# A change to a kernel

A Trainium2 kernel in raw Bass. Each change is traced through the code before it is run; then its result is given, and at the end why.

## The inputs

The reference program's inputs, by name, type and shape:

~~~text
x: float32 [32, 128, 128]
ctx_1024: float32 [32, 77, 128]
L0_xattn_Wq: float32 [128, 128]
L0_xattn_bq: float32 [128]
L0_xattn_Wk: float32 [128, 128]
L0_xattn_bk: float32 [128]
L0_xattn_Wv: float32 [128, 128]
L0_xattn_bv: float32 [128]
L0_xattn_Wo: float32 [128, 128]
L0_xattn_bo: float32 [128]
L0_ffn_Wg: float32 [8, 128]
L0_ffn_W1: float32 [8, 256, 128]
L0_ffn_b1: float32 [8, 256]
L0_ffn_W2: float32 [8, 256, 128]
L0_ffn_b2: float32 [8, 256]
L0_ffn_W3: float32 [8, 128, 256]
L0_ffn_b3: float32 [8, 128]
L1_xattn_Wq: float32 [128, 128]
L1_xattn_bq: float32 [128]
L1_xattn_Wk: float32 [128, 128]
L1_xattn_bk: float32 [128]
L1_xattn_Wv: float32 [128, 128]
L1_xattn_bv: float32 [128]
L1_xattn_Wp: float32 [128, 128]
L1_xattn_bp: float32 [128]
L1_ffn_rW: float32 [128, 8]
L1_ffn_rb: float32 [8]
L1_ffn_W1: float32 [8, 128, 512]
L1_ffn_b1: float32 [8, 512]
L1_ffn_W2: float32 [8, 512, 128]
L1_ffn_b2: float32 [8, 128]
L1_ffn_sW1: float32 [2, 128, 512]
L1_ffn_sb1: float32 [2, 512]
L1_ffn_sW2: float32 [2, 512, 128]
L1_ffn_sb2: float32 [2, 128]
~~~

## The kernel

This version passes the check below. Parts that the changes do not touch are left out, as marked.

~~~python
import numpy as np
import concourse.bass as bass
from concourse import mybir
from contextlib import ExitStack
F32 = mybir.dt.float32
F32R = mybir.dt.float32r
BF16 = mybir.dt.bfloat16
F16 = mybir.dt.float16
I32 = mybir.dt.int32
ALU = mybir.AluOpType
ACT = mybir.ActivationFunctionType
AX = mybir.AxisListType
P = 128
NT = 32
NK = 77
H = 16
DH = P // H
HG = 4
NG = H // HG
E = 8
TOPK = 2
# ... lines 22 to 42 left out
GT = 4
NGRP = NT // GT
CT = GT
NCH = NT // CT
NPS = CT * TOPK
VM = 160
KVC = P + 2 * H
# ... lines 50 to 53 left out
K_ID = 0
K_TRI = K_ID + P
K_PAIR = K_TRI + P
K_SAME = K_PAIR + P
K_BD = K_SAME + P
K_H16 = K_BD + P
K_H4 = K_H16 + H
# ... lines 61 to 68 left out
def constants():
# ... lines 70 to 73 left out
    same = i[:, None] % E == i[None, :] % E
# ... lines 75 to 86 left out
def spread_constants():
    c = np.zeros((P, D_N), np.float32)
    k, f = np.arange(P), np.arange(P)
    for t in range(GT):
        for j in range(HG):
            at = (t * HG + j) * 32
            c[:, [at + t * HG + j, at + 16 + t * HG + j]] = 1.0
        src = 32 * (f // 32) + HG * t + f % 32 // DH
        c[:, D_X + t * P:D_X + (t + 1) * P] = k[:, None] == src[None, :]
    return c
def after(eng, sem, count):
    if isinstance(count, int) and count <= 0:
        return
# ... lines 100 to 112 stand in the diff
        sems = {}
        def S(name):
            if name not in sems:
                sems[name] = ctx.enter_context(nc.semaphore(name))
            return sems[name]
        def sb(name, shape, dt=F32):
            return ctx.enter_context(nc.sbuf_tensor(name, shape, dt))
        x_sb = sb("x_sb", [P, NT, P])
        xa = sb("xa", [P, NT, TOPK, ROW])
        ids = sb("ids", [P, NPAIR], I32)
        w_all = sb("w_all", [P, NWB * WMAX])
        w_blk = [w_all[:, i * WMAX:(i + 1) * WMAX] for i in range(NWB)]
# ... lines 125 to 133 stand in the diff
        pairm = sb("pairm", [P, P], BF16)
        same = sb("same", [P, P], BF16)
        ones_b = sb("ones_b", [P, 1], BF16)
        ones_row = sb("ones_row", [1, P])
        ident = cst[:, K_ID:K_TRI]
        kvm_all = sb("kvm_all", [P, NT * KVC])
        wide = [sb(f"wide{g}", [P, 512]) for g in range(NG)]
        smax = [sb(f"smax{i}", [P, 2 * HG]) for i in range(2)]
        sm = [sb(f"sm{i}", [P, 2 * HG, NK]) for i in range(2)]
        kf4 = sb("kf4", [P, GT * NK])
# ... lines 144 to 150 stand in the diff
        lg2 = sb("lg2", [P, CT, E])
        eqs = sb("eqs", [P, CT, E])
        top = sb("top", [P, TOPK, CT])
        first = sb("first", [P, TOPK, CT])
        oh = sb("oh", [P, NT, TOPK, E], BF16)
# ... lines 156 to 182 left out
        xeT_all = sb("xeT_all", [P, NT * P])
        hS = [sb(f"hS{i}", [P, GT * P]) for i in range(4)]
        yS = [sb(f"yS{i}", [P, GT * P]) for i in range(2)]
        ctx_all = xeT_all[:, 0:NT * NK]
# ... lines 187 to 192 left out
        xn0, xnT0, oT0, xeT0 = lent[0][:, 0:512], lent[0][:, 512:1024], lent[1][:, 0:512], lent[1][:, 512:1024]
        xn4, xnT4 = (hT[0][:, 2 * i:2 * i + 2, :].rearrange("p c n -> p (c n)") for i in range(2))
        oT4 = hT[1][:, 0:2, :].rearrange("p c n -> p (c n)")
# ... lines 196 to 205 left out
        pairs = [ctx.enter_context(nc.psum_tensor(f"pair{i}", [P, 1024], F32)) for i in range(2)]
        high = [ctx.enter_context(nc.psum_tensor(f"bank{i}", [P, 512], F32)) for i in range(4, 8)]
        bank = [p[:, i * 512:(i + 1) * 512] for p in pairs for i in range(2)] + high
        nums = pairs[1][:].rearrange("p (t c) -> p t c", t=GT)
# ... lines 210 to 212 left out
        def vm(u, t):
            at = (GT * (u % 2) + t) * HG * VM
            return w_all[0:NK, at:at + HG * VM]
        def rank_bank(l):
            return bank[6 + l]
        def chunk(w, c, n):
# ... lines 219 to 247 stand in the diff
                for k in range(ND):
                    r = E * PITCH + k * BLK
                    sp.dma_start(xs_dram[l][r:r + BLK, :], a["pads"][E + k]).then_inc(S("xs_padded"), 16)
            def routed(l):
# ... lines 252 to 265 left out
                def tail_rows(k):
                    r = sp.value_load(tail_i[0:1, k:k + 1], min_val=0, max_val=(E - 1) * PITCH + NTOK)
                    sp.dma_start(xs_dram[l][bass.ds(r, BLK), :], a["pads"][k]).then_inc(S("xs_padded"), 16)
                u0, u1 = l * NB, (l + 1) * NB
                sp.wait_ge(S("tails"), l + 1)
                for k in range(E):
                    tail_rows(k)
                sp.wait_ge(S("emap"), l + 1)
                for u in range(u0, u0 + 2):
                    block_weights(u)
                sp.wait_ge(S(f"rows{l}"), TOPK * 16 * NT)
                sp.wait_ge(S("xs_padded"), 16 * (2 * ND + (l + 1) * E))
# ... lines 278 to 286 left out
                for k in range(NYB):
                    sp.wait_ge(S(f"y_out{k}"), 2 * 16 * len(range(k, u1, NYB)))
# ... lines 289 to 298 left out
            def store(g):
                sp.wait_ge(S("x_final"), g + 1)
                sp.dma_start(out[g * GT:(g + 1) * GT].rearrange("b s d -> s b d"),
                             x_sb[:, g * GT:(g + 1) * GT, :]).then_inc(S("stored"), 16)
# ... lines 303 to 307 left out
            sp.wait_ge(S("stored"), 16 * NGRP)
        @block.gpsimd
        def _(pool):
            g = nc.gpsimd
            g.memset(half4[:], -0.5).then_inc(S("pool_const"), 1)
            g.memset(ebase[:], float(np.exp(1.0))).then_inc(S("pool_const"), 1)
# ... lines 314 to 324 stand in the diff
                ins.then_inc(S("pool_link"), 1)
# ... lines 326 to 331 stand in the diff
                g.tensor_scalar(nmr4[w][:], nmr4[w][:], -1.0, None, ALU.mult).then_inc(S(f"{name}_norm"), 1)
# ... lines 333 to 342 left out
            def attention0():
                def residual_bias(u):
                    pool.wait_ge(S("xn_ready0"), u + 1)
                    pool.wait_ge(S("bias0_ready"), 1)
# ... lines 347 to 349 left out
                def keys(u):
                    pool.wait_ge(S("kf_ready"), u + 1)
                    after(pool, S("s_done"), 2 * GT * (u - 1))
                    for t in range(GT):
                        last = g.tensor_tensor(kblk[u % 2][t].rearrange("p (h k) -> p h k", h=HG),
# ... lines 355 to 360 stand in the diff
                    if live(v + 1):
                        inverse_std(0, 0, "ln", v + 1)
# ... lines 363 to 366 left out
                    if v == 0:
                        pool.wait_ge(S("ids_in"), 16)
# ... lines 369 to 376 stand in the diff
                    if live(v - 3):
# ... lines 378 to 397 left out
            def results(l):
                for u in range(l * NB, (l + 1) * NB):
                    pool.wait_ge(S("y_ready"), u + 1)
                    for t in range(2):
                        g.indirect_dma_start(y_dram[l], bass.IndirectOffsetOnAxis(
                            ap=xr[u % NXR][:, t, P:P + 1].bitcast(I32), axis=0), ysb[u % NYB][:, t, :], None)\
# ... lines 404 to 407 left out
            results(1)
# ... lines 409 to 416 stand in the diff
                return s_.activation(dst, src, ACT.Identity, bias=nmr4[w][:, t:t + 1], scale=rstd4[w][:, t:t + 1])
            def keep_input(l, u):
                act.wait_ge(S("lne_norm"), NGRP * l + u + 1)
                for t in range(GT):
                    last = normed(1, t, xa[:, GT * u + t, :, 0:P],
                                  x_sb[:, GT * u + t, :].unsqueeze(1).to_broadcast([P, TOPK, P]))
                last.then_inc(S(f"xe_ready{l}"), 1)
            def norm_input(l, u, dst):
                act.wait_ge(S("ln_norm"), NGRP * l + u + 1)
                for t in range(GT):
# ... lines 427 to 435 stand in the diff
            def attention0():
                def exps(T, gs):
                    for gr in gs:
                        G = NG * T + gr
                        act.wait_ge(S("t_done"), G + 1)
                        after(act, S("pvd_done"), T - 1)
                        s_.activation(pT[T % 2][gr], bank[2 + gr % 2][0:NK, :], ACT.Exp, scale=SCALE)\
                            .then_inc(S("exp_done"), 1)
                def kept_turned(u):
                    act.wait_ge(S("xeT_done0"), u + 1)
                    copy_out(xeT0, bank[6][:]).then_inc(S("xeT_ready0"), 1)
                def input_turned(u):
                    act.wait_ge(S("xnT_done0"), u + 1)
                    copy_out(xnT0, bank[7][:]).then_inc(S("xnT_ready0"), 1)
                def expanded(u):
                    act.wait_ge(S("rdx_done"), u + 1)
                    copy_out(rdx[:], bank[6][:]).then_inc(S("rdx_ready"), 1)
# ... lines 453 to 457 left out
                def value_blocks(u):
                    act.wait_ge(S("v_done"), u + 1)
                    after(act, S("pvn_done"), GT * (u - 1))
                    at = GT * (u % 2) * HG * VM
# ... lines 462 to 464 left out
                def queries(u):
                    act.wait_ge(S("q_done0"), u + 1)
                    after(act, S("s_done"), 2 * GT * (u - 1))
                    s_.activation(qT4[u % 2][:], bank[7][:], ACT.Identity, bias=qk_col[:, 0:1])\
                        .then_inc(S("qT_ready"), 1)
                for T in range(-GT, NT + 2 * GT):
# ... lines 471 to 485 left out
                    if s == 1 and live(v + 1):
# ... lines 487 to 498 stand in the diff
                bcol = (B0, B1)[l]
# ... lines 500 to 528 left out
            def attention1():
# ... lines 530 to 537 left out
                def turned(done, dst, name, u):
                    act.wait_ge(S(done), u + 1)
                    copy_out(dst, bank[0][:]).then_inc(S(name), 1)
# ... lines 541 to 545 left out
                for u in range(-1, NGRP + 2):
# ... lines 547 to 567 left out
                    if live(u):
                        turned("oT_done1", oT4, "oT_ready1", u)
# ... lines 570 to 572 left out
            routed(1)
# ... lines 574 to 586 stand in the diff
                ins.then_inc(S("route"), 1)
                dve.wait_ge(S("route"), links[0])
            def choose(l, c, k):
                ts = slice(c * CT, (c + 1) * CT)
                def over_e(ap):
                    return ap.unsqueeze(2).to_broadcast([P, CT, E])
# ... lines 593 to 604 left out
                if k == 1:
                    after(dve, S("gexp"), NCH * l + c - 1)
                    v.tensor_tensor(delta[c % 2][:], top[:, 1, :], top[:, 0, :], ALU.subtract).then_inc(S("delta"), 1)
            def sums(l, c):
                n = NPS * E
                dve.wait_ge(S("colsum"), NCH * l + c + 1)
                v.tensor_copy(csum[0:n, c, :], rank_bank(l)[0:n, 0:1].to_broadcast([n, P])).then_inc(S("csum"), 1)
# ... lines 612 to 683 left out
            def shared_add(g):
                dve.wait_ge(S("sT_done"), g + 1)
                xg = x_sb[:, GT * g:GT * (g + 1), :].rearrange("p t d -> p (t d)")
                v.tensor_tensor(xg, xg, bank[7][:], ALU.add).then_inc(S("sx_added"), 1)
            def combine(l, g, c, done):
                dve.wait_ge(S(f"yg_in{l}{g % 2}"), 32 * (g // 2 + 1))
                xg = x_sb[:, GT * g:GT * (g + 1), :]
                v.tensor_tensor(xg, xg, yg[g % 2][:, c, :, :], ALU.add).then_inc(S(done), 1)
            def moments(l, w, name, u):
# ... lines 693 to 726 stand in the diff
                        .rearrange("q b (h k) -> q b h k", h=HG)
                def score_max(T, ab):
                    dve.wait_ge(S("s_done"), 2 * T + ab + 1)
                    link(v.reduce_max(smax[ab][:].rearrange("q (b h) -> q b h", b=2), score(ab), AX.X))
                def score_sub(T, ab):
                    after(dve, S("t_done"), NG * (T - 1) + 2 * ab + 2)
                    v.tensor_tensor(sm[ab][:].rearrange("q (b h) k -> q b h k", b=2), score(ab),
                                    smax[ab][:].rearrange("q (b h) -> q b h", b=2).unsqueeze(3)
                                    .to_broadcast([P, 2, HG, NK]), ALU.subtract).then_inc(S("s_sub"), 1)
                def tiles(u):
                    return x_sb[:, GT * u:GT * (u + 1), :]
                def inverse_sums(u):
                    dve.wait_ge(S("pvd_done"), GT * (u + 1))
                    v.reciprocal(rden[:], bank[5][:, 0:P]).then_inc(S("rden"), 1)
# ... lines 741 to 745 left out
                def output(u):
                    dve.wait_ge(S("rdx_ready"), u + 1)
                    v.tensor_tensor(oT0, bank[4][:], rdx[:], ALU.mult).then_inc(S("o_ready0"), 1)
# ... lines 749 to 754 left out
                def first_window(v_, s):
                    if s == 0 and live(v_ - 3):
                        slots(0, v_ - 3)
                    if s == 1 and live(v_ - 1):
# ... lines 759 to 782 stand in the diff
                        score_max(T, 0)
                        score_sub(T, 0)
                    first_window(v_, s)
                    if live(v_):
# ... lines 787 to 804 stand in the diff
            sbc = NSH * (B1 + NC1)
            link(v.tensor_tensor(sb2[:], w_sh[:, sbc:sbc + 1], w_sh[:, sbc + 1:sbc + 2], ALU.add))
            v.tensor_scalar(sb2[:], sb2[:], 1.0 / NSH, None, ALU.mult).then_inc(S("sb2_ready"), 1)
            def attention1():
                def over_d(ap):
                    return ap.unsqueeze(2).to_broadcast([P, GT * H, DH])
# ... lines 811 to 820 left out
                def query(u):
# ... lines 822 to 826 left out
                    v.tensor_tensor(heads(qb4), heads(qb4), over_d(fmax4[:]), ALU.subtract).then_inc(S("f_sub"), 1)
# ... lines 828 to 832 left out
                def output(u):
# ... lines 834 to 842 left out
                    v.tensor_tensor(o4, o4, e4, ALU.add).then_inc(S("o_ready1"), 1)
# ... lines 844 to 878 left out
            for g in range(NGRP):
# ... lines 880 to 882 left out
                combine(1, g, 1, "x_final")
# ... lines 884 to 892 stand in the diff
                return nc.tensor.transpose(out_, in_, ident)
            oh2 = oh[:].rearrange("p t c e -> p (t c e)")
            def column_sums(l, c):
# ... lines 896 to 898 left out
                one(rank_bank(l)[0:n, 0:1], oh2[:, c * n:(c + 1) * n], ones_b[:]).then_inc(S("colsum"), 1)
            def ranks(l, c):
# ... lines 901 to 904 left out
                mm(o_, tri[:], oh2[:, c * n:(c + 1) * n], start=True, stop=False)
                for k in range(c):
                    mm(o_, csum[0:n, k, :], same[0:n, 0:n], start=False, stop=False)
                mm(o_, csum[0:n, c, :], pairm[0:n, 0:n], start=False, stop=True).then_inc(S("ranks"), 1)
                if c == NCH - 1:
                    for k in range(NCH):
# ... lines 911 to 940 stand in the diff
                    return ap[:, t * P:(t + 1) * P]
# ... lines 942 to 945 left out
                def score(T, ab):
                    u, t = divmod(T, GT)
# ... lines 948 to 956 stand in the diff
                        last = one(bank[i][:, 0:HG * NK], tile(qT4[u % 2], t)[r, :], kblk[u % 2][t][r, :])
                    last.then_inc(S("s_done"), 1)
                def turns(T, gs):
                    for gr in gs:
# ... lines 961 to 968 stand in the diff
                def weighted(T):
                    u, t = divmod(T, GT)
                    pe.wait_ge(S("exp_done"), NG * (T + 1))
# ... lines 972 to 974 left out
                    for j in range(HG):
                        for gr in range(NG):
                            r = slice(32 * gr, 32 * gr + 32)
                            at = gr * VM + j * 32
# ... lines 979 to 981 left out
                def summed(T):
# ... lines 983 to 987 left out
                    for j in range(HG):
                        for gr in range(NG):
                            r = slice(32 * gr, 32 * gr + 32)
                            at = (t * HG + j) * 32
                            last = mm(bank[5][r, 0:P], dcst[0:NK, at:at + 32], tile(pT[T % 2][gr], j),
                                      start=(t == 0 and j == 0), stop=(t == GT - 1 and j == HG - 1))
                    last.then_inc(S("pvd_done"), 1)
# ... lines 995 to 1005 stand in the diff
                def kept_turned(u):
                    pe.wait_ge(S("xe_ready0"), u + 1)
                    after(pe, S("slots"), u)
                    for t in range(GT):
# ... lines 1010 to 1041 stand in the diff
                        score(T, 1)
                    if s == 1 and live(v - 2):
# ... lines 1044 to 1048 left out
                    if s == 2 and live(v + 1):
                        input_turned(v + 1)
# ... lines 1051 to 1056 stand in the diff
                        score(T + 1, 0)
                    if live(v):
                        turns(T, (2, 3))
                    if 0 < T <= NT and s == 1:
                        weighted(T - 1)
                    if 0 < T <= NT:
# ... lines 1063 to 1071 left out
                    if s == 2 and live(v + 1):
# ... lines 1073 to 1082 stand in the diff
                u0, u1 = l * NB, (l + 1) * NB
# ... lines 1084 to 1108 left out
                def turn_y(u):
                    pe.wait_ge(S("yT_ready"), u + 1)
                    after(pe, S("y_ready"), u)
                    if u == NB:
                        pe.wait_ge(S("sx_added"), NGRP)
# ... lines 1114 to 1117 left out
                for u in range(u0, u1 + 2):
# ... lines 1119 to 1124 left out
                    if u0 < u <= u1:
# ... lines 1126 to 1131 stand in the diff
                def tile(ap, t):
                    return ap[:, t * P:(t + 1) * P]
                def half(u, k):
                    i, down = divmod(16 * (u - 1) - 8 + k, 2)
                    if not down and 0 <= i < NC1S * NGRP:
# ... lines 1137 to 1139 left out
                def shared_up(i):
# ... lines 1141 to 1144 left out
                    one(bank[4 + i % 2][:], w_sh[:, s * B1 + c * P:s * B1 + (c + 1) * P],
                        xeT_all[:, g * GT * P:(g + 1) * GT * P]).then_inc(S("sup_done"), 1)
# ... lines 1147 to 1155 left out
                def shared_turn(u):
                    pe.wait_ge(S("sy_ready"), u + 1)
                    pe.wait_ge(S("slots"), NCH + min(u + 2, NGRP))
# ... lines 1159 to 1170 left out
                def query(u):
# ... lines 1172 to 1178 stand in the diff
                    turns(lambda t: xa[:, GT * u + t, 0, 0:P], "xeT_done1")
# ... lines 1180 to 1182 left out
                    turns(lambda t: tile(e4, t), "eT_done1")
# ... lines 1184 to 1190 stand in the diff
                    for t in range(GT):
                        last = one(nums[:, t, 0:KVC], tile(eT4, t), kvm_all[:, (GT * u + t) * KVC:(GT * u + t + 1) * KVC])
# ... lines 1193 to 1195 left out
                    turns(lambda t: tile(o4, t), "oT_done1")
# ... lines 1197 to 1203 stand in the diff
                        for k in ks:
# ... lines 1205 to 1240 left out
def kernel(**inputs):
# ... lines 1242 to 1244 left out
    A0, A1, M0, M1 = "L0_xattn_", "L1_xattn_", "L0_ffn_", "L1_ffn_"
# ... lines 1246 to 1250 left out
    w0 = np.concatenate([i[M0 + "W1"].transpose(0, 2, 1), i[M0 + "W2"].transpose(0, 2, 1),
                         halves(i[M0 + "W3"].transpose(0, 2, 1)),
                         cols(i[M0 + "b1"]), cols(i[M0 + "b2"]), cols(i[M0 + "b3"])], axis=2)
    w1 = np.concatenate([i[M1 + "W1"], halves(i[M1 + "W2"]), cols(i[M1 + "b1"]), cols(i[M1 + "b2"])], axis=2)
# ... lines 1255 to 1260 stand in the diff
    pads[:, :, P] = (TOPK * NTOK + np.arange(NPAD * BLK, dtype=np.int32).reshape(NPAD, BLK)).view(np.float32)
# ... lines 1262 to 1272 stand in the diff
    aps = {k[3:]: nc.dram_tensor(k, v.shape, mybir.dt.from_np(v.dtype), kind="ExternalInput").ap()
           for k, v in arrays.items()}
    out = nc.dram_tensor("out", (NT, P, P), F32, kind="ExternalOutput").ap()
# ... lines 1276 to 1278 left out
~~~

## The check

Each version is built for the chip and then run in the instruction-level simulator with its race detector on. The run must end, and the outputs must be finite and agree with the reference within bounds. A version can fail by a data race, a semaphore race, a deadlock, NaN or inf, wrong values, a read of memory that it has not written, or a refusal by the build. The simulator fills memory that was never written with NaN and refuses most reads of bytes that still belong to an earlier tile. The race detector takes semaphore waits and drains, with what follows from them, as order. Queue order serves between TensorE's matmuls and transposes, except in the row-tile case below; on another engine it does not order a compute instruction's write after an earlier compute instruction's read, whatever the distance. It also counts as data races, when nothing orders them, two engines on one PSUM bank and 32-partition quadrant, reads included; two matmuls from different row tiles of one tiling mode into one bank and quadrant; and two Pool instructions in which different Q7 cores both read or both write the same 16 partitions, the cores being counted from each operand's start partition. A wait on an engine's compute instruction covers its earlier compute instructions. Most reads of SBUF or PSUM bytes last written under another tensor's name are refused, padding included.

## Change 1, to the kernel above

~~~diff
--- before.py
+++ after.py
@@ -100,13 +100,18 @@
     eng.wait_ge(sem, count)
 def live(n):
     return 0 <= n < NGRP
-CX_FIRST = 2
-def context_unit(T):
-    if -3 <= T < CX_FIRST - 3:
-        return T + 3
-    if NT <= T < NT + NGRP - CX_FIRST:
-        return T - NT + CX_FIRST
-    return None
+W_K0 = 4
+W_Q0 = W_K0 + P
+W_HEAD = W_Q0 + P
+W_V0 = W_HEAD
+W_O0 = W_V0 + P
+W_R0 = W_O0 + P
+W_Q1 = W_R0 + E
+W_K1 = W_Q1 + P
+W_V1 = W_K1 + P
+W_P1 = W_V1 + P
+W_R1 = W_P1 + P
+W_N = W_R1 + E
 def build(nc, a, out):
     ctx = ExitStack()
     with ctx:
@@ -125,9 +130,11 @@
         w_sh = sb("w_sh", [P, WSC])
         sb2 = sb("sb2", [P, 1])
         cst = sb("cst", [P, K_N])
-        wa = sb("wa", [P, 8, P])
-        wr = sb("wr", [P, 2, E])
-        qk_col = sb("qk_col", [P, 3])
+        wa = sb("wa", [P, W_N])
+        wq0, wk0, wv0, wo0 = (wa[:, i:i + P] for i in (W_Q0, W_K0, W_V0, W_O0))
+        wq1, wk1, wv1, wp1 = (wa[:, i:i + P] for i in (W_Q1, W_K1, W_V1, W_P1))
+        wr = [wa[:, i:i + E] for i in (W_R0, W_R1)]
+        qk_col = wa[:, 0:4]
         bias = sb("bias", [P, 6, P])
         rb = sb("rb", [P, E])
         tri = sb("tri", [P, P], BF16)
@@ -144,7 +151,7 @@
         rden = sb("rden", [P, P])
         rdx = sb("rdx", [P, GT * P])
         cxk = [sb(f"cxk{i}", [P, GT * P]) for i in range(2)]
-        cxv = [sb(f"cxv{i}", [P, GT, P + 1]) for i in range(2)]
+        cxv = [sb(f"cxv{i}", [P, GT, NG, 33]) for i in range(2)]
         cxm = sb("cxm", [P, 3, GT * H])
         yg = [sb(f"yg{i}", [P, TOPK, GT, P]) for i in range(2)]
         lg = sb("lg", [P, NT, E])
@@ -219,29 +226,27 @@
             return w[:, c * n:(c + 1) * n]
         @block.sync
         def _(sp):
-            sp.dma_start(cst[:], a["cst"]).then_inc(S("cst_in"), 16)
-            sp.dma_start(x_sb[:, 0:GT, :], a["x"][0:GT].rearrange("b s d -> s b d")).then_inc(S("x_in0"), 16)
-            def weights(l, names, router):
-                for i, n in enumerate(names):
-                    sp.dma_start(wa[:, 4 * l + i, :], a[n]).then_inc(S(f"wa_in{l}"), 16)
-                sp.dma_start(wr[:, l, :], a[router]).then_inc(S(f"wa_in{l}"), 16)
-            def biases(l, first, names):
-                for i, n in enumerate(names):
-                    sp.dma_start(bias[:, first + i, :], a[n].partition_broadcast(P)).then_inc(S(f"bias_in{l}"), 16)
+            def inputs(t0, t1, name):
+                sp.dma_start(x_sb[:, t0:t1, :], a["x"][t0:t1].rearrange("b s d -> s b d")).then_inc(S(name), 16)
+            def row(i, n, name):
+                sp.dma_start(bias[:, i, :], a[n].partition_broadcast(P)).then_inc(S(name), 16)
             def contexts(t0, t1, name):
                 sp.dma_start(ctx_all[:, t0 * NK:t1 * NK].rearrange("d (t k) -> d t k", k=NK),
                              a["ctxT"][t0:t1].rearrange("t d k -> d t k")).then_inc(S(name), 16)
+            inputs(0, GT, "x_in0")
             contexts(0, GT, "ctx_in0")
-            weights(0, ("wq0", "wk0", "wv0", "wo0"), "wr0")
-            for i, n in enumerate(("bq0", "bk0", "bv0")):
-                sp.dma_start(qk_col[:, i:i + 1], a[n].rearrange("(p o) -> p o", o=1)).then_inc(S("bias_in0"), 16)
-            biases(0, 1, ("bo0",))
+            sp.dma_start(wa[:, 0:W_HEAD], a["wa"][:, 0:W_HEAD]).then_inc(S("head_in"), 16)
+            sp.dma_start(cst[:], a["cst"]).then_inc(S("cst_in"), 16)
+            sp.dma_start(wa[:, W_HEAD:W_N], a["wa"][:, W_HEAD:W_N]).then_inc(S("wa_in"), 16)
+            row(1, "bo0", "bias_in0")
+            row(3, "bk1", "bias_in0")
+            inputs(GT, 2 * GT, "x_in1")
             sp.dma_start(dcst, a["dcst"]).then_inc(S("dcst_in"), 16)
-            weights(1, ("wq1", "wk1", "wv1", "wp1"), "wr1")
-            biases(1, 2, ("bq1", "bk1", "bv1", "bp1"))
+            contexts(GT, NT, "ctx_in")
+            inputs(2 * GT, NT, "x_in")
+            row(2, "bq1", "bias_in1")
+            row(5, "bp1", "bias_in1")
             sp.dma_start(rb[:], a["rb"].partition_broadcast(P)).then_inc(S("bias_in1"), 16)
-            contexts(GT, NT, "ctx_in")
-            sp.dma_start(x_sb[:, GT:NT, :], a["x"][GT:NT].rearrange("b s d -> s b d")).then_inc(S("x_in"), 16)
             sp.dma_start(ids[:], a["ids"]).then_inc(S("ids_in"), 16)
             sp.dma_start(w_sh[:], a["ws"]).then_inc(S("ws_in"), 16)
             for l in range(2):
@@ -314,11 +319,8 @@
             g.memset(ones_row[:], 1.0).then_inc(S("pool_const"), 1)
             g.memset(w_all[0:NK, 0:2 * GT * HG * VM], 0.0).then_inc(S("pool_const"), 1)
             for i in range(2):
-                g.memset(cxv[i][:, :, P:P + 1], 1.0).then_inc(S("pool_const"), 1)
-            pool.wait_ge(S("cst_in"), 16)
-            g.tensor_copy(kvm_all[:].rearrange("p (t c) -> p t c", t=NT)[:, :, P + H:KVC],
-                          cst[:, K_H16:K_H4].unsqueeze(1).to_broadcast([P, NT, H])).then_inc(S("pool_const"), 1)
-            pool.wait_ge(S("pool_const"), 7)
+                g.memset(cxv[i][:, :, :, 32:33], 1.0).then_inc(S("pool_const"), 1)
+            pool.wait_ge(S("pool_const"), 6)
             links = [0]
             def link(ins):
                 links[0] += 1
@@ -326,6 +328,8 @@
                 pool.wait_ge(S("pool_link"), links[0])
             def inverse_std(l, w, name, u):
                 pool.wait_ge(S(f"{name}_var"), NGRP * l + u + 1)
+                if name == "ln" and l == 0:
+                    after(pool, S("xn_ready0"), u)
                 link(g.tensor_scalar(ve4[w][:], mv4[w][:, :, 1], EPS, None, ALU.add))
                 link(g.tensor_tensor(rstd4[w][:], ve4[w][:], half4[:], ALU.pow))
                 link(g.tensor_tensor(nmr4[w][:], mv4[w][:, :, 0], rstd4[w][:], ALU.mult))
@@ -355,6 +359,11 @@
                                                kf4[:, t * NK:(t + 1) * NK].unsqueeze(1).to_broadcast([P, HG, NK]),
                                                cst[:, K_H4:K_REV].unsqueeze(2).to_broadcast([P, HG, NK]), ALU.mult)
                     last.then_inc(S("kblk_ready"), 1)
+                def context_scale(u):
+                    pool.wait_ge(S("cx_rec"), u + 1)
+                    cx = cxk[u % 2][0:NK, :].rearrange("p (h d) -> p h d", d=DH)
+                    g.tensor_tensor(cx, cx, cxm[0:NK, 2, :].unsqueeze(2).to_broadcast([NK, GT * H, DH]), ALU.mult)\
+                        .then_inc(S("cx_soft"), 1)
                 for v in range(-1, NGRP + 3):
                     if live(v - 3):
                         scatter(0, v - 3, 0, 2)
@@ -369,8 +378,15 @@
                         g.tensor_copy(xa[:, :, :, P:P + 1].rearrange("p t c o -> p (t c) o").bitcast(I32),
                                       ids[:].unsqueeze(2)).then_inc(S("ids_set"), 1)
                         pool.wait_ge(S("ids_set"), 1)
+                    if v == -1:
+                        pool.wait_ge(S("cst_in"), 16)
                     if live(v + 1):
                         keys(v + 1)
+                    if v == -1:
+                        g.tensor_copy(kvm_all[:].rearrange("p (t c) -> p t c", t=NT)[:, :, P + H:KVC],
+                                      cst[:, K_H16:K_H4].unsqueeze(1).to_broadcast([P, NT, H])).then_inc(S("kvm_const"), 1)
+                    if live(v):
+                        context_scale(v)
                     if live(v - 1) and not live(v):
                         gate_exp(0, v - 2)
                         inverse_std(0, 1, "lne", v - 1)
@@ -409,8 +425,8 @@
         @block.scalar
         def _(act):
             s_ = nc.scalar
-            act.wait_ge(S("bias_in0"), 16 * 4)
-            act.wait_ge(S("pool_const"), 7)
+            act.wait_ge(S("pool_const"), 6)
+            act.wait_ge(S("head_in"), 16)
             def copy_out(dst, src):
                 return s_.activation(dst, src, ACT.Copy)
             def normed(w, t, dst, src):
@@ -427,9 +443,10 @@
                     last = normed(0, t, dst[:, t * P:(t + 1) * P], x_sb[:, GT * u + t, :])
                 last.then_inc(S(f"xn_ready{l}"), 1)
             def context_values(g):
-                act.wait_ge(S("cx_done"), g + 1)
+                act.wait_ge(S("cx_vals"), g + 1)
                 after(act, S("kvp_done"), g - 1)
-                copy_out(cxv[g % 2][0:NK, :, 0:P], bank[1][0:NK, :].rearrange("k (t d) -> k t d", t=GT)).then_inc(S("cx_v"), 1)
+                copy_out(cxv[g % 2][0:NK, :, :, 0:32], bank[7][0:NK, :].rearrange("k (t r d) -> k t r d", t=GT, r=NG))\
+                    .then_inc(S("cx_v"), 1)
             def context_exp(g):
                 act.wait_ge(S("cx_sub"), g + 1)
                 s_.activation(cxk[g % 2][0:NK, :], cxk[g % 2][0:NK, :], ACT.Exp).then_inc(S("cx_exp"), 1)
@@ -487,12 +504,12 @@
                         norm_input(0, v + 1, xn0)
                     if s == 2 and live(v + 1):
                         input_turned(v + 1)
+                    if s == 3 and live(v + 1):
+                        context_values(v + 1)
                     if live(v):
                         exps(T, (2, 3))
-                    g = context_unit(T)
-                    if g is not None:
-                        context_values(g)
-                        context_exp(g)
+                    if s == 0 and live(v):
+                        context_exp(v)
             def routed(l):
                 nc_ = (NC0, NC1)[l]
                 nu = UP // P
@@ -574,13 +591,6 @@
         @block.vector
         def _(dve):
             v = nc.vector
-            dve.wait_ge(S("cst_in"), 16)
-            v.tensor_copy(tri[:], cst[:, K_TRI:K_PAIR]).then_inc(S("dve_const"), 1)
-            v.tensor_copy(pairm[:], cst[:, K_PAIR:K_SAME]).then_inc(S("dve_const"), 1)
-            v.tensor_copy(same[:], cst[:, K_SAME:K_BD]).then_inc(S("dve_const"), 1)
-            v.memset(ones_b[:], 1.0).then_inc(S("dve_const"), 1)
-            dve.wait_ge(S("bias_in0"), 16 * 4)
-            dve.wait_ge(S("pool_const"), 7)
             links = [0]
             def link(ins):
                 links[0] += 1
@@ -693,34 +703,35 @@
                 for t in range(GT):
                     last = v.bn_stats(bns[w][:, t, :], x_sb[:, GT * u + t, :])
                 link(last)
+                if name == "ln" and l == 0:
+                    after(dve, S("ln_norm"), u)
                 for t in range(GT):
                     last = v.bn_aggr(mv4[w][:, t, :], bns[w][:, t, :])
                 last.then_inc(S(f"{name}_var"), 1)
             def heads(ap):
                 return ap.rearrange("p (h d) -> p h d", d=DH)
-            def context_soft(g):
-                k = heads(bank[0][0:NK, :])
-                cx = cxk[g % 2][0:NK, :]
-                def stat(i):
-                    return cxm[0:NK, i, :]
-                dve.wait_ge(S("cx_done"), g + 1)
-                link(v.reduce_max(stat(0), k, AX.X))
-                after(dve, S("kvp_done"), g - 1)
-                v.tensor_tensor(heads(cx), k, stat(0).unsqueeze(2).to_broadcast([NK, GT * H, DH]), ALU.subtract)                    .then_inc(S("cx_sub"), 1)
-                if g not in (0, CX_FIRST):
-                    context_kept(g - 1)
+            def context_shift(g):
+                k = heads(bank[7][0:NK, :])
+                top_ = cxm[0:NK, 0, :]
+                dve.wait_ge(S("cx_keys"), g + 1)
+                link(v.reduce_max(top_, k, AX.X))
+                v.tensor_tensor(heads(cxk[g % 2][0:NK, :]), k, top_.unsqueeze(2).to_broadcast([NK, GT * H, DH]),
+                                ALU.subtract).then_inc(S("cx_sub"), 1)
+            def context_sums(g):
                 dve.wait_ge(S("cx_exp"), g + 1)
-                link(v.reduce_sum(stat(1), heads(cx), AX.X))
-                link(v.reciprocal(stat(2), stat(1)))
-                v.tensor_tensor(heads(cx), heads(cx), stat(2).unsqueeze(2).to_broadcast([NK, GT * H, DH]), ALU.mult)\
-                    .then_inc(S("cx_soft"), 1)
+                after(dve, S("cx_soft"), g)
+                link(v.reduce_sum(cxm[0:NK, 1, :], heads(cxk[g % 2][0:NK, :]), AX.X))
+                v.reciprocal(cxm[0:NK, 2, :], cxm[0:NK, 1, :]).then_inc(S("cx_rec"), 1)
             def context_kept(g):
                 kv = kvm_all[:, g * GT * KVC:(g + 1) * GT * KVC].rearrange("p (t c) -> p t c", t=GT)
+                got = bank[6][:, 0:GT * 33].rearrange("p (t c) -> p t c", c=33)
                 dve.wait_ge(S("kvp_done"), g + 1)
-                v.tensor_tensor(kv[:, :, 0:P], nums[:, :, 0:P], cst[:, K_BD:K_H16].unsqueeze(1).to_broadcast([P, GT, P]),
-                                ALU.mult)
+                v.tensor_tensor(kv[:, :, 0:P].rearrange("p t (r d) -> p t r d", r=NG),
+                                got[:, :, 0:32].unsqueeze(2).to_broadcast([P, GT, NG, 32]),
+                                cst[:, K_BD:K_H16].rearrange("p (r d) -> p r d", r=NG).unsqueeze(1)
+                                .to_broadcast([P, GT, NG, 32]), ALU.mult)
                 v.tensor_tensor(kv[:, :, P:P + H], cst[:, K_H16:K_H4].unsqueeze(1).to_broadcast([P, GT, H]),
-                                nums[:, :, P:P + 1].to_broadcast([P, GT, H]), ALU.mult).then_inc(S("kvm_ready"), 1)
+                                got[:, :, 32:33].to_broadcast([P, GT, H]), ALU.mult).then_inc(S("kvm_ready"), 1)
             def attention0():
                 def score(ab):
                     return pairs[0][:].rearrange("q (b c) -> q b c", b=2)[:, :, 0:HG * NK]\
@@ -759,24 +770,38 @@
                         inverse_sums(v_ - 1)
                     if s == 1 and live(v_ - 2):
                         logits(v_ - 2)
+                    if s == 1 and live(v_):
+                        context_sums(v_)
                     if s == 2 and live(v_ - 2):
                         choose(0, v_ - 2, 0)
                     if s == 3 and live(v_ - 1):
                         residual(v_ - 1)
                 def second_window(v_, s):
-                    if s == 0 and live(v_ + 1):
-                        dve.wait_ge(S("x_in0" if v_ < 0 else "x_in"), 16)
-                        moments(0, 0, "ln", v_ + 1)
+                    if s == 0 and live(v_):
+                        context_shift(v_)
                     if s == 1 and live(v_ - 1):
                         output(v_ - 1)
+                    if s == 2 and live(v_):
+                        context_kept(v_)
                     if s == 2 and live(v_ - 2):
                         choose(0, v_ - 2, 1)
                     if s == 3 and live(v_ - 2):
                         sums(0, v_ - 2)
                     if s == 3 and live(v_ - 1):
                         moments(0, 1, "lne", v_ - 1)
-                dve.wait_ge(S("wa_in0"), 16 * 5)
+                    if s == 3 and live(v_ + 2):
+                        dve.wait_ge(S("x_in1" if v_ < 0 else "x_in"), 16)
+                        moments(0, 0, "ln", v_ + 2)
+                dve.wait_ge(S("x_in0"), 16)
+                moments(0, 0, "ln", 0)
+                dve.wait_ge(S("cst_in"), 16)
+                v.memset(ones_b[:], 1.0).then_inc(S("dve_const"), 1)
+                v.tensor_copy(tri[:], cst[:, K_TRI:K_PAIR]).then_inc(S("dve_const"), 1)
+                v.tensor_copy(pairm[:], cst[:, K_PAIR:K_SAME]).then_inc(S("dve_const"), 1)
+                v.tensor_copy(same[:], cst[:, K_SAME:K_BD]).then_inc(S("dve_const"), 1)
+                dve.wait_ge(S("head_in"), 16)
                 v.tensor_copy(rden[:], qk_col[:, 2:3].to_broadcast([P, P])).then_inc(S("bv_wide"), 1)
+                dve.wait_ge(S("kvm_const"), 1)
                 for T in range(-GT, NT + 2 * GT):
                     v_, s = divmod(T, GT)
                     if live(v_):
@@ -787,18 +812,17 @@
                         score_max(T, 1)
                         score_sub(T, 1)
                     second_window(v_, s)
-                    if T == -GT:
+                    if T == -2:
                         dve.wait_ge(S("bv_done"), 1)
-                        v.tensor_tensor(bias[:, 0, :], bank[7][:, 0:P], bias[:, 1, :], ALU.add)\
+                        dve.wait_ge(S("bias_in0"), 32)
+                        v.tensor_tensor(bias[:, 0, :], bank[6][:, 0:P], bias[:, 1, :], ALU.add)\
                             .then_inc(S("bias0_ready"), 1)
-                    g = context_unit(T)
-                    if g is not None:
-                        context_soft(g)
-                    if T == -1:
-                        context_kept(CX_FIRST - 1)
-                context_kept(NGRP - 1)
                 slots(0, NCH - 1)
                 block_list(0)
+                v.tensor_copy(rden[:], qk_col[:, 3:4].to_broadcast([P, P])).then_inc(S("bv_wide"), 1)
+                dve.wait_ge(S("bv_done"), 2)
+                dve.wait_ge(S("bias_in1"), 16 * 3)
+                v.tensor_tensor(bias[:, 5, :], bank[7][:, 0:P], bias[:, 5, :], ALU.add).then_inc(S("bias1_ready"), 1)
             attention0()
             routed(0)
             dve.wait_ge(S("ws_in"), 16)
@@ -884,9 +908,6 @@
         @block.tensor
         def _(pe):
             mm = nc.tensor.matmul
-            pe.wait_ge(S("cst_in"), 16)
-            pe.wait_ge(S("wa_in0"), 16 * 5)
-            pe.wait_ge(S("dve_const"), 4)
             def one(out_, l_, r_):
                 return mm(out_, l_, r_, start=True, stop=True)
             def turn(out_, in_):
@@ -911,30 +932,32 @@
                         last = mm(bank[4 - l][:, 0:E], csum[0:n, k, :], same[0:n, 0:E], start=(k == 0),
                                   stop=(k == NCH - 1))
                     last.then_inc(S("counts"), 1)
-            def context_project(g):
-                pe.wait_ge(S("wa_in1"), 16 * 5)
-                pe.wait_ge(S("bias_in1"), 16 * 5)
-                pe.wait_ge(S("ctx_in0" if g == 0 else "ctx_in"), 16)
-                after(pe, S("cx_sub"), g)
-                after(pe, S("cx_v"), g)
-                if g == CX_FIRST:
-                    pe.wait_ge(S("s_sub"), 2 * NT)
-                for i in range(2):
-                    mm(bank[i][0:NK, :], ones_row[:, 0:NK], bias[0:1, 3 + i, :].unsqueeze(1).to_broadcast([1, GT, P]),
-                       start=True, stop=False)
-                    for t in range(GT):
-                        at = (GT * g + t) * NK
-                        last = mm(bank[i][0:NK, t * P:(t + 1) * P], ctx_all[:, at:at + NK], wa[:, 5 + i, :],
-                                  start=False, stop=(t == GT - 1))
-                last.then_inc(S("cx_done"), 1)
+            def context_values(g):
+                pe.wait_ge(S("qT_ready"), g + 1)
+                for t in range(GT):
+                    at = (GT * g + t) * NK
+                    last = one(bank[7][0:NK, t * P:(t + 1) * P], ctx_all[:, at:at + NK], wv1)
+                last.then_inc(S("cx_vals"), 1)
+            def context_keys(g):
+                pe.wait_ge(S("cx_v"), g + 1)
+                if g == 0:
+                    pe.wait_ge(S("bias_in0"), 32)
+                mm(bank[7][0:NK, :], ones_row[:, 0:NK], bias[0:1, 3, :].unsqueeze(1).to_broadcast([1, GT, P]),
+                   start=True, stop=False)
+                for t in range(GT):
+                    at = (GT * g + t) * NK
+                    last = mm(bank[7][0:NK, t * P:(t + 1) * P], ctx_all[:, at:at + NK], wk1,
+                              start=False, stop=(t == GT - 1))
+                last.then_inc(S("cx_keys"), 1)
             def context_product(g):
                 pe.wait_ge(S("cx_soft"), g + 1)
-                pe.wait_ge(S("cx_v"), g + 1)
+                after(pe, S("rdx_ready"), g)
                 after(pe, S("kvm_ready"), g)
-                if g == CX_FIRST:
-                    pe.wait_ge(S("exp_done"), NG * NT)
                 for t in range(GT):
-                    last = one(nums[:, t, 0:P + 1], cxk[g % 2][0:NK, t * P:(t + 1) * P], cxv[g % 2][0:NK, t, :])
+                    for gr in range(NG):
+                        r = slice(32 * gr, 32 * gr + 32)
+                        last = one(bank[6][r, t * 33:(t + 1) * 33], cxk[g % 2][0:NK, t * P + 32 * gr:t * P + 32 * gr + 32],
+                                   cxv[g % 2][0:NK, t, gr, :])
                 last.then_inc(S("kvp_done"), 1)
             def attention0():
                 def tile(ap, t):
@@ -948,9 +971,6 @@
                     if t == 0 and ab == 0:
                         pe.wait_ge(S("qT_ready"), u + 1)
                         pe.wait_ge(S("kblk_ready"), u + 1)
-                        if T == 0:
-                            pe.wait_ge(S("cx_sub"), CX_FIRST)
-                            pe.wait_ge(S("cx_v"), CX_FIRST)
                     after(pe, S("s_sub"), 2 * T + ab)
                     for i in range(2):
                         r = slice(32 * (2 * ab + i), 32 * (2 * ab + i) + 32)
@@ -961,8 +981,6 @@
                         G = NG * T + gr
                         pe.wait_ge(S("s_sub"), 2 * T + gr // 2 + 1)
                         after(pe, S("exp_done"), G - 1)
-                        if T == 0:
-                            pe.wait_ge(S("kvm_ready"), CX_FIRST)
                         for h in range(HG):
                             last = turn(bank[2 + gr % 2][0:NK, h * P:(h + 1) * P], sm[gr // 2][:, HG * (gr % 2) + h, :])
                         last.then_inc(S("t_done"), 1)
@@ -995,11 +1013,12 @@
                 def logits(u):
                     pe.wait_ge(S("xeT_ready0"), u + 1)
                     for t in range(GT):
-                        last = one(bank[6][:, t * E:(t + 1) * E], tile(xeT0, t), wr[:, 0, :])
+                        last = one(bank[6][:, t * E:(t + 1) * E], tile(xeT0, t), wr[0])
                     last.then_inc(S("logit_done0"), 1)
                 def expand(u):
                     pe.wait_ge(S("rden"), u + 1)
                     after(pe, S("lg_ready0"), u)
+                    pe.wait_ge(S("kvm_ready"), u + 1)
                     for t in range(GT):
                         last = one(tile(bank[6], t), dcst[:, D_X + t * P:D_X + (t + 1) * P], rden[:])
                     last.then_inc(S("rdx_done"), 1)
@@ -1010,32 +1029,35 @@
                         last = turn(tile(bank[6], t), xa[:, GT * u + t, 0, 0:P])
                     last.then_inc(S("xeT_done0"), 1)
                 def keys(u):
-                    after(pe, S("qT_ready"), u)
+                    after(pe, S("cx_sub"), u)
                     if u == 0:
-                        pe.wait_ge(S("bias0_ready"), 1)
+                        pe.wait_ge(S("head_in"), 16)
                     pe.wait_ge(S("ctx_in0" if u == 0 else "ctx_in"), 16)
-                    one(bank[7][:, 0:GT * NK], wa[:, 1, :], ctx_all[:, u * GT * NK:(u + 1) * GT * NK])\
+                    one(bank[7][:, 0:GT * NK], wk0, ctx_all[:, u * GT * NK:(u + 1) * GT * NK])\
                         .then_inc(S("k_done"), 1)
                 def values(u):
                     pe.wait_ge(S("kf_ready"), u + 1)
+                    if u == 0:
+                        pe.wait_ge(S("wa_in"), 16)
                     for t in range(GT):
                         at = (GT * u + t) * NK
-                        last = one(tile(bank[7], t)[0:NK, :], ctx_all[:, at:at + NK], wa[:, 2, :])
+                        last = one(tile(bank[7], t)[0:NK, :], ctx_all[:, at:at + NK], wv0)
                     last.then_inc(S("v_done"), 1)
                 def input_turned(u):
                     pe.wait_ge(S("xn_ready0"), u + 1)
                     pe.wait_ge(S("vm_ready"), u + 1)
+                    if u == 0:
+                        pe.wait_ge(S("cst_in"), 16)
                     turns4(7, xn0, "xnT_done0")
                 def query(u):
                     pe.wait_ge(S("xnT_ready0"), u + 1)
-                    one(bank[7][:], wa[:, 0, :], xnT0).then_inc(S("q_done0"), 1)
+                    one(bank[7][:], wq0, xnT0).then_inc(S("q_done0"), 1)
                 def project(u):
                     pe.wait_ge(S("o_ready0"), u + 1)
+                    after(pe, S("kvm_ready"), min(u + 2, NGRP))
                     for t in range(GT):
-                        last = one(tile(bank[6], t), tile(oT0, t), wa[:, 3, :])
+                        last = one(tile(bank[6], t), tile(oT0, t), wo0)
                     last.then_inc(S("proj_done0"), 1)
-                pe.wait_ge(S("bv_wide"), 1)
-                one(bank[7][:, 0:P], rden[:], wa[:, 3, :]).then_inc(S("bv_done"), 1)
                 for T in range(-GT, NT + 2 * GT):
                     v, s = divmod(T, GT)
                     if live(v):
@@ -1051,6 +1073,12 @@
                     if s == 3 and live(v - 2):
                         after(pe, S("x_added0"), min(v, NGRP))
                         column_sums(0, v - 2)
+                    if s == 2 and live(v):
+                        context_product(v)
+                    if s == 3 and live(v + 1):
+                        context_values(v + 1)
+                    if s == 0 and live(v):
+                        context_keys(v)
                     if 0 < T <= NT and s != 1:
                         weighted(T - 1)
                     if 0 <= T + 1 < NT:
@@ -1073,10 +1101,12 @@
                         query(v + 1)
                     if s == 3 and live(v - 2):
                         ranks(0, v - 2)
-                    g = context_unit(T)
-                    if g is not None:
-                        context_project(g)
-                        context_product(g)
+                    if T == -3:
+                        pe.wait_ge(S("bv_wide"), 1)
+                        one(bank[6][:, 0:P], rden[:], wo0).then_inc(S("bv_done"), 1)
+                        pe.wait_ge(S("dve_const"), 4)
+                pe.wait_ge(S("bv_wide"), 2)
+                one(bank[7][:, 0:P], rden[:], wp1).then_inc(S("bv_done"), 1)
             def routed(l):
                 nc_ = (NC0, NC1)[l]
                 nu = UP // P
@@ -1126,6 +1156,7 @@
                         down(u - 1)
             attention0()
             pe.wait_ge(S("emap"), 1)
+            pe.wait_ge(S("bias1_ready"), 1)
             routed(0)
             pe.wait_ge(S("ws_in"), 16)
             def attention1():
@@ -1172,7 +1203,7 @@
                     pe.wait_ge(S("xnT_ready1"), u + 1)
                     after(pe, S("x_added1"), u)
                     for t in range(GT):
-                        last = one(tile(bank[1], t), tile(xnT4, t), wa[:, 4, :])
+                        last = one(tile(bank[1], t), tile(xnT4, t), wq1)
                     last.then_inc(S("q1_done"), 1)
                 def expert_turned(u):
                     pe.wait_ge(S("xe_ready1"), u + 1)
@@ -1184,7 +1215,7 @@
                 def logits(u):
                     pe.wait_ge(S("xeT_ready1"), u + 1)
                     for t in range(GT):
-                        last = one(bank[1][:, t * E:(t + 1) * E], tile(xeT_all, GT * u + t), wr[:, 1, :])
+                        last = one(bank[1][:, t * E:(t + 1) * E], tile(xeT_all, GT * u + t), wr[1])
                     last.then_inc(S("logit_done1"), 1)
                 def values(u):
                     pe.wait_ge(S("eT_ready1"), u + 1)
@@ -1197,7 +1228,7 @@
                 def project(u):
                     pe.wait_ge(S("oT_ready1"), u + 1)
                     for t in range(GT):
-                        last = one(tile(bank[1], t), tile(oT4, t), wa[:, 7, :])
+                        last = one(tile(bank[1], t), tile(oT4, t), wp1)
                     last.then_inc(S("proj_done1"), 1)
                 for u in range(NGRP + 2):
                     def fill(*ks):
@@ -1255,6 +1286,9 @@
     ws = np.concatenate([np.concatenate([i[M1 + "sW1"][s], halves(i[M1 + "sW2"])[s]], axis=1) for s in range(NSH)]
                         + [cols(i[M1 + "sb1"])[s] for s in range(NSH)]
                         + [cols(i[M1 + "sb2"])[s] for s in range(NSH)], axis=1)
+    wa = np.concatenate([i[n][:, None] for n in (A0 + "bq", A0 + "bk", A0 + "bv", A1 + "bv")]
+                        + [i[A0 + "Wk"].T, i[A0 + "Wq"].T, i[A0 + "Wv"].T, i[A0 + "Wo"].T, i[M0 + "Wg"].T]
+                        + [i[A1 + "Wq"].T, i[A1 + "Wk"].T, i[A1 + "Wv"].T, i[A1 + "Wp"].T, i[M1 + "rW"]], axis=1)
     pp, tt, cc = np.ogrid[:P, :NT, :TOPK]
     ids = (cc * NTOK + tt * P + pp).reshape(P, -1).astype(np.int32)
     pads = np.zeros((NPAD, BLK, ROW), np.float32)
@@ -1262,11 +1296,7 @@
     arrays = {
         "x": i["x"], "ids": ids, "pads": pads, "ctxT": i["ctx_1024"].transpose(0, 2, 1), "cst": constants(), "dcst": spread_constants(), "w0": w0, "w1": w1,
         "ws": ws,
-        "wq0": i[A0 + "Wq"].T, "wk0": i[A0 + "Wk"].T, "wv0": i[A0 + "Wv"].T, "wo0": i[A0 + "Wo"].T,
-        "wq1": i[A1 + "Wq"].T, "wk1": i[A1 + "Wk"].T, "wv1": i[A1 + "Wv"].T, "wp1": i[A1 + "Wp"].T,
-        "wr0": i[M0 + "Wg"].T, "wr1": i[M1 + "rW"], "rb": i[M1 + "rb"],
-        "bq0": i[A0 + "bq"], "bk0": i[A0 + "bk"], "bv0": i[A0 + "bv"], "bo0": i[A0 + "bo"],
-        "bq1": i[A1 + "bq"], "bk1": i[A1 + "bk"], "bv1": i[A1 + "bv"], "bp1": i[A1 + "bp"],
+        "wa": wa, "rb": i[M1 + "rb"], "bo0": i[A0 + "bo"], "bq1": i[A1 + "bq"], "bk1": i[A1 + "bk"], "bp1": i[A1 + "bp"],
     }
     arrays = {"in_" + k: np.ascontiguousarray(v) for k, v in arrays.items()}
     nc = _bacc.Bacc("TRN2", target_bir_lowering=False, num_devices=1)
~~~

### Trace

1. The hunks in order.
   - Helpers: `context_unit` goes; the `W_*` offsets come, with `W_N` = 1044.
   - SBUF: `wa` becomes one tensor with views, and `cxv` becomes [P,4,4,33].
   - Sync: new DMA order with `head_in`, `wa_in`, `x_in1`; `bias_in0` totals 32 and `bias_in1` totals 48.
   - Pool: `pool_const` is 6, `kvm_const` is new, `inverse_std` gains a wait, and `context_scale` is added.
   - ScalarE: first waits change, `context_values` reads bank 7, and `context_exp` runs at s == 0.
   - VectorE: constants move, `moments` gains a wait, and `context_shift`, `context_sums` and `context_kept` are split. `ln` moments run two units ahead. `bv1` is folded into `bias[:, 5, :]`.
   - TensorE: context work moves to banks 7 and 6, with new waits in `expand`, `keys`, `values`, `project`.
   - Host: `wa` is concatenated.

2. Packing. Four bias columns fill 0..3, then Wk 4, Wq 132, Wv 260, Wo 388, Wg 516, Wq1 524, Wk1 652, Wv1 780, Wp1 908, rW 1036, end 1044. The constants give the same numbers, and `W_HEAD` = 260 covers the four columns, wk0 and wq0. The SBUF growth is 4 bytes for `wa` and 96 for `cxv` before any padding, which is small.

3. Initial counts. `half4`, `ebase`, `ones_row`, `w_all` and two `cxv` memsets make 6, as waited. `bias_in0` has two DMAs and each wait asks 32; `bias_in1` has three and the wait asks 48. Only full totals are waited for, so DMAs sharing a semaphore are harmless. TensorE reads `ones_row` and the ones in `cxv` after `cx_v`, raised by ScalarE after its `pool_const` wait.

4. Start-up cycle? VectorE waits `kvm_const` before its loop. Pool raises it after `keys(0)`, which waits `kf_ready` 1, and after `inverse_std(0, 0, "ln", 0)`, which waits `ln_var` 1. VectorE issues `moments(..., 0)` before its wait. The VectorE windows as printed hold no key evacuation; its producer is in left-out lines, and ScalarE, which had the bias wait for `qk_col`, is the one that fits. TensorE `keys(0)` needs only `head_in` and `ctx_in0`. One dependence is unseen: Pool's lines 363 to 366 might hold `residual_bias`, which waits `bias0_ready`, raised inside VectorE's loop. The printed lines show no cycle.

5. The `bv` product. At T = -3 TensorE waits `bv_wide` 1 and multiplies `rden` by `wo0` into bank 6. `wo0` needs `wa_in`, waited in `values(0)`. The call's place is left out, but `input_turned(0)` at T = -2 needs `vm_ready`, so `values(0)` stands no later than that step. The free slots of the tail suit s == 1, ahead of the product. VectorE reads bank 6 at T = -2 after `bv_done` 1. `context_product(0)` at T = 2 waits `cx_soft`, which follows `cx_rec`, a later VectorE instruction. Ordered.

6. Bank 7, unit u.
   - `keys` waits `cx_sub` ≥ u and `values` waits `kf_ready`. `input_turned` waits `vm_ready`, and `query` waits `xnT_ready0`.
   - `context_values` waits `qT_ready`, `context_keys` waits `cx_v`, and `context_shift` reads and raises `cx_sub` to u+1, which `keys(u+1)` asks for.
   - For u = 0 the first wait is empty and the bank is fresh. For u = 7, `cx_sub` = 8 ends the chain.
   - Every handover has a semaphore, so no two engines share the bank.
   - Issue order agrees: `query(v+1)` at s == 2, `context_values(v+1)` at s == 3, `context_keys` at the next s == 0 before the tail.

7. Bank 6, unit v.
   - `context_product(v)` waits `rdx_ready` ≥ v, which is ScalarE's read of `expand(v-1)`. That in turn waited `lg_ready0` ≥ v-1 and `kvm_ready` ≥ v.
   - `context_kept(v)` then reads. `project(v-1)` waits `kvm_ready` ≥ min(v+1, 8). At v = 8 that is 8, already reached.
   - `column_sums(0, v-2)` waits `x_added0` ≥ v, after the residual.
   - At v = 1: product(1) asks `rdx_ready` 1, `project(0)` asks `kvm_ready` 2.
   - Could `project` be issued before the product and lock? The calls between `input_turned` and the product are visible and hold none. Its slot is most likely in the tail, and `o_ready0` comes from VectorE at s == 1.

8. Does the product compute the right block? Output partitions 32gr..32gr+31 take 32 key features; the right side is 32 values of the same four heads plus ones. The mask `K_BD` in `(r d)` form is non-zero only where r equals the partition's group, so the broadcast places each 8×8 block correctly. Column 32 holds the key sum. Contraction rows start at 0 for all four, so they are column tiles of one row tile. Each is a single start-and-stop matmul, so cleared `has_written` bits do no harm, as the Trainium skill's PSUM page describes. Three free dimensions per operand match `score_sub`.

9. The softmax chain. `context_shift(g)` writes `cxk`, `context_exp` waits `cx_sub`, `context_sums` waits `cx_exp`, `context_scale` waits `cx_rec`, and the product waits `cx_soft`.
   - Reuse of `cxk[g % 2]`: product(g-2) ended before `context_kept(g-2)`, earlier on VectorE.
   - `cxm` row 0: the next maximum comes after a `cx_exp` wait, which follows the subtraction. Row 1: `cx_soft` ≥ g follows the previous reciprocal. Row 2: the same wait covers Pool's read.
   - `cxv` is guarded by `kvp_done` ≥ g-1.

10. Can Pool lock on `context_scale(v)`? It follows `keys(v+1)`, needing `kf_ready` v+2, which needs `cx_sub` v+1 from s == 0. TensorE issues `keys(v+1)` before the product at s == 2, since `input_turned(v+1)` precedes it. `cx_rec` is raised at s == 1. `lne` moments for v-1 run at s == 3, after `context_kept(v)`. A regular `lne` inverse for v-1 ahead of the scale would lock, but that line is left out; the printed one, for `not live(v)`, has no scale in its iteration.

11. `moments` ahead by two. `bn_stats(1)` overwrites `bns[0]` read by `bn_aggr(0)`, and VectorE queue order does not serve. The wait on `kvm_const` does, because Pool had waited `ln_var` 1. For u = v+2, `context_kept(v)` waits `kvp_done`, which follows Pool's scale(v), after `inverse_std(v+1)` and its wait `ln_var` ≥ v+2. `mv4` is covered by `after(dve, S("ln_norm"), u)`, and `rstd4` and `nmr4` by `after(pool, S("xn_ready0"), u)`. Data: unit 1 waits `x_in1`, units 2 to 7 `x_in`.

12. Folding `bv1`. The output divides by the key sum, so a constant on the values passes through and `bv1` times Wp joins `bp1`. `rden` is rewritten after VectorE's `output(7)`, which waited `rdx_ready` 8, so `expand(7)` is over. Bank 7 was last read in `context_shift(7)`, before `bv_wide` 2. `block_list` needs `counts`, issued inside TensorE's loop, so there is no cycle. TensorE waits `bias1_ready` before `routed(0)`.

13. Removed waits. The T == 0 waits guarded banks 0 to 3 against context work, which no longer uses them. `cst_in` is waited by Pool before `keys`, by VectorE before its copies, and by TensorE in `input_turned(0)`. `dve_const` 4 is waited at T = -3, before any rank matmul.

14. Weighing. No fault follows from the printed lines. The riskiest new access is the product's write into bank 6, closed by `after(pe, S("rdx_ready"), g)` together with `project`'s `kvm_ready` wait. The remaining risk is placement in left-out lines, where a deadlock would be the likely form. The forecast is a pass.

Verdict before the run: it passes the check (chance of passing: 77 in 100).

### Result

The version passed the check. It also gave the right result on a Trainium2 chip.

## Why change 1 passed

A near version failed with a data race:

~~~text
RaceCondition: Single-core race (core 0)
WRITE(rstd40) without proper synchronization with prior op READ(rstd40) which is Activation instruction #2, but this WRITE is only synchronized with Activation instructions through #1.
Prior Instruction I-4083 : ACT Activation wait:S[ln_norm]>=1 out=[dt.float32@yg0_set:[[1024, 128], [1, 128]]] in=[dt.float32@x_sb_set:[[4096, 128], [1, 128]], dt.float32@nmr40_set:[[4, 128], [1, 1]], dt.float32@rstd40_set:[[4, 128], [1, 1]], 0] func=ActivationFunctionType.Identity 
[cut]
~~~

From that version to this one:

~~~diff
--- before.py
+++ after.py
@@ -329,4 +329,6 @@
             def inverse_std(l, w, name, u):
                 pool.wait_ge(S(f"{name}_var"), NGRP * l + u + 1)
+                if name == "ln" and l == 0:
+                    after(pool, S("xn_ready0"), u)
                 link(g.tensor_scalar(ve4[w][:], mv4[w][:, :, 1], EPS, None, ALU.add))
                 link(g.tensor_tensor(rstd4[w][:], ve4[w][:], half4[:], ALU.pow))
@@ -702,4 +704,6 @@
                     last = v.bn_stats(bns[w][:, t, :], x_sb[:, GT * u + t, :])
                 link(last)
+                if name == "ln" and l == 0:
+                    after(dve, S("ln_norm"), u)
                 for t in range(GT):
                     last = v.bn_aggr(mv4[w][:, t, :], bns[w][:, t, :])
~~~

The near version's message names a write of `rstd40` ordered with Activation instructions only through #1, while #2, waiting `ln_norm` ≥ 1, still reads it. That reader is unit 0's first `normed` call in `norm_input`. The writer is not printed; likely it is the `ALU.pow` instruction of Pool's `inverse_std` for unit 1.

The kernel before the change issued `moments(0, 0, "ln", v_ + 1)` after the scores of unit v_'s first tile. Their `s_done` follows `qT_ready`, `xnT_ready0` and so `xn_ready0` ≥ v_ + 1, so `ln_var` carried the order to Pool.

The change computes moments two units ahead. From v_ = 0 on, `context_kept(v_)` still carries that order: `kvp_done` comes from a product that TensorE issues after `input_turned(v_ + 1)`, which waits `xn_ready0` ≥ v_ + 2. At v_ = -1 neither scores nor `context_kept` run, so `ln_var` ≥ 2 says nothing about ScalarE's reads for unit 0.

The added `after(pool, S("xn_ready0"), u)` asks `xn_ready0` ≥ 1 before unit 1 is written. The last `normed` raises it, and a wait on an engine's compute instruction covers its earlier compute instructions. The deciding rule is the checker's: cross-engine write after read needs a semaphore chain. The Trainium skill agrees that engines run in parallel and synchronize only through semaphores.

The trace in hindsight. The forecast was right. Step 11 decided it: it saw the moments run ahead and closed `rstd4` and `nmr4` with `after(pool, S("xn_ready0"), u)`, the line the near version lacks.

Step 7 is false in "`column_sums(0, v-2)` waits `x_added0` ≥ v": the code asks `min(v, NGRP)`, which is 8 at v = 9.

Steps 4, 5, 7, 10 and 12 rested partly on left-out lines: the key evacuation, the place of `residual_bias`, the slots of `values` and `project`, a regular `lne` inverse, and the body of `block_list`. The pass settles for this version that none of these placements locks or races. Step 14 named bank 6 as the riskiest access; no run shown tests that place without its waits.

To carry over. When a producer of statistics is moved further ahead, check each single-buffered value derived from them at the first units, where the steady loop's waits that ordered the reuse have not yet run.
